# A change to a kernel

A Trainium2 kernel in raw Bass. Each change is traced through the code before it is run; then its result is given, and at the end why.

## The inputs

The reference program's inputs, by name, type and shape:

~~~text
L0_attn_x: float32 [4, 1024, 128]
L0_attn_Wqkv: float32 [128, 384]
L0_attn_Wo: float32 [128, 128]
L0_attn_conv_w: float32 [128, 7]
L0_ffn_gate_W: float32 [128, 8]
L0_ffn_W1: float32 [8, 128, 64]
L0_ffn_b1: float32 [8, 64]
L0_ffn_W2: float32 [8, 64, 128]
L0_ffn_b2: float32 [8, 128]
L0_ffn_Ws1: float32 [128, 64]
L0_ffn_bs1: float32 [64]
L0_ffn_Ws2: float32 [64, 128]
L0_ffn_bs2: float32 [128]
L0_ffn_route_scale: float32 []
~~~

## The kernel

This version passes the check below. Parts that the changes do not touch are left out, as marked.

~~~python
from contextlib import ExitStack
import numpy as np
import concourse.bass as bass
from concourse import mybir
F32 = mybir.dt.float32
BF16 = mybir.dt.bfloat16
ALU = mybir.AluOpType
ACT = mybir.ActivationFunctionType
AX_X = mybir.AxisListType.X
P = 128
HEADS = 8
HD = P // HEADS
TAPS = 7
EXPERTS = 8
HID = 64
T = 1024
NT = T // P
HALF = 512
TPH = HALF // P
EPS = 1e-5
BIG = 3.0e38
PRE = 512
VPRE = 64
LOW = -1
TERMS = [128, 512, 256, 0, 1, 2, 4, 8, 16, 32, 64, LOW]
NM = len(TERMS)
M_LOW = TERMS.index(LOW)
M_128 = TERMS.index(128)
M_TILES = TERMS.index(512)
M_SHIFT = TERMS.index(1)
SHIFTS = TERMS[M_SHIFT:M_LOW]
NV = M_LOW
SLOTS, QUADS = 3, 4
TERM_BUFS = 4
WARM_UP = 20
FIRST_FILL_SUM, FIRST_FILL_X, FIRST_FILL_TERMS = 20, 40, 10
FILL_FRONT = 5
FILL_LAST = 10
CH = 5
N_DMA = 16
SHIFT_ROWS = 112
N_SHIFT_DMA = 16 * sum(3 if P - off > SHIFT_ROWS else 2 for off in SHIFTS)
N_PSA_FULL, N_PSA_FREE = 16, 14
PSA_V_TOK, PSA_FK_TOK, PSA_SCORES, PSA_SCORES_T, PSA_X, PSA_K, PSA_Q, PSA_V = range(8)
PSA_AHEAD = 2 * 4
N_PRODUCTS = (4, 8, 11)
N_SOFTMAX_STEPS = 11
N_FIRST_STEPS = 4
N_SUMS, N_SIDE = 4, 2
N_FRONT = 3
N_HIDDEN = 4
X3, C4, LOGITS = range(N_FRONT)
N_GATE_STEPS = 24
LAST_BANKS = (0, 1, 2, 3, 0, 1, 2, 0)
LAST_GATE_STEPS = (12, 15, 18, 21)
def upto(b, per_batch, n):
    return b * per_batch + n
def filled(b, use, half):
    return upto(b, N_PSA_FULL, PSA_AHEAD + 2 * use + half + 1)
def psF_bank(u, use):
    return upto(u, N_FRONT + N_HIDDEN, use) % 2
def freed(b, use, half):
    return upto(b, N_PSA_FREE, PSA_AHEAD + 2 * (use - (use > PSA_SCORES_T)) + half + 1)
class Chain:
    def __init__(self, sem, per_batch):
        self.sem, self.per_batch = sem, per_batch
    def start(self, eng, b):
        self.eng, self.b, self.n = eng, b, 0
    def __call__(self, ins):
        self.n += 1
        ins.then_inc(self.sem, 1)
        self.eng.wait_ge(self.sem, upto(self.b, self.per_batch, self.n))
    def done(self):
        assert self.n == self.per_batch, (self.n, self.per_batch)
def block_kernel(nc, x, Wqkv, Wo, conv_w, gate_W, W1, b1, W2, b2, Ws1, bs1, Ws2, bs2, route_scale, out):
    B = x.shape[0]
    x_tok = x.rearrange("b (j p) c -> b p j c", p=P)
    out_tok = out.rearrange("b (j p) c -> b p j c", p=P)
    with ExitStack() as ctx:
        def sb(name, shape, dt=F32):
            return ctx.enter_context(nc.sbuf_tensor(name, shape, dt))
        def psum(name, shape, dt=F32):
            return ctx.enter_context(nc.psum_tensor(name, shape, dt))
        def sem(name):
            return ctx.enter_context(nc.semaphore(name))
        ctx.enter_context(nc.allow_non_contiguous_dma(reason="small bias vectors"))
        ident = sb("ident", [P, P])
        identb = sb("identb", [P, P], BF16)
        head_sel = sb("head_sel", [P, HEADS])
        head_mask = sb("head_mask", [P, P])
        slot_sel = sb("slot_sel", [P, SLOTS, 32])
        ksum_sel = sb("ksum_sel", [P, 32])
        mask = sb("mask", [P, NT, NM, HEADS])
        first_pref = sb("first_pref", [P, TPH, EXPERTS])
        gate_sel = sb("gate_sel", [24, 4, P], BF16)
        table_load = sb("table_load", [P, 1])
        neg_half = sb("neg_half", [P, NT])
        wqkv = sb("wqkv", [P, 3 * P])
        wo = sb("wo", [P, P])
        cw = sb("cw", [P, TAPS])
        w1 = sb("w1", [P, CH * P])
        w2 = sb("w2", [P, CH, P])
        b1c = sb("b1c", [P, 4])
        bs1c = sb("bs1c", [P, 1])
        rscale = sb("rscale", [P, 1])
        row_mean = sb("row_mean", [P, 1 + CH])
        x_in = sb("x_in", [P, NT, P])
        x_res = sb("x_res", [P, NT, P])
        xn = sb("xn", [P, NT, P])
        x2 = sb("x2", [P, NT, P])
        xn3 = sb("xn3", [P, NT, P])
        fk_tok = sb("fk_tok", [P, NT, P])
        v_tok = sb("v_tok", [P, NT, P])
# ... lines 114 to 154 left out
        psA = psum("psA", [P, 2, HALF])
        psG = psum("psG", [P, 2, HALF])
        psH = psum("psH", [P, HALF])
        psY = psum("psY", [P, HALF])
        psF = psum("psF", [P, 2, HALF])
# ... lines 160 to 185 left out
        front_full, front_free = sem("front_full"), sem("front_free")
        hidden_full, hidden_free = sem("hidden_full"), sem("hidden_free")
        gates_turned, shared_ready = sem("gates_turned"), sem("shared_ready")
        gate_spread, gated = sem("gate_spread"), sem("gated")
        gate_step, gT_ready, experts_summed = sem("gate_step"), sem("gT_ready"), sem("experts_summed")
        ss4_ready, out_scaled, x2_added = sem("ss4_ready"), sem("out_scaled"), sem("x2_added")
# ... lines 192 to 194 left out
        def bank(tile):
            return tile // TPH, bass.ts(tile % TPH, P)
        def first_bank(use, half):
            return {PSA_K: psA, PSA_Q: psF, PSA_V: psG, PSA_FK_TOK: psF}[use][:, half, :]
        def first_count(use, half):
            return 7 + half if use == PSA_V else 3 + 2 * half + (use == PSA_Q)
        def first_tap(tap):
            return (convT[0][:], tapT[0][:], tapT[1][:], tapT[2][:], gate_shared[:], x3T[:], hid[:, 0, :])[tap]
        def tap_home(b, tap):
            return (convT[b % 2], tapT[0], tapT[1], tapT[2], kexp, qexp, fkT)[tap][:]
        def product(eng, s, q, t0=0, t1=T):
            off = TERMS[SLOTS * q + s]
            t0 = max(t0, HALF if off == 512 else 0)
            return eng.tensor_tensor(prods[:, QUADS * (s % 2) + q, t0:t1], qT[:, t0:t1],
                                     kT[:, PRE - off + t0:PRE - off + t1], ALU.mult)
        def x2_of(u):
            return x2[:] if u < 2 * B - 2 else qexp[:].rearrange("p (j c) -> p j c", c=P)
        def front(u, use):
            if u < 2 * B - 1:
                return psF[:, psF_bank(u, use), :]
            return psY[:] if use == C4 else psH[:]
        def last_chunk(u, c):
            return N_HIDDEN * (u - (2 * B - 2)) + c
        def hidden_bank(u, c):
            if u < 2 * B - 2:
                return psF[:, psF_bank(u, N_FRONT + c), :]
            return (psF[:, 0, :], psF[:, 1, :], psY[:], psA[:, 0, :])[LAST_BANKS[last_chunk(u, c)]]
        def attended(half):
            return psH[:] if half else psY[:]
        def outputs(u):
            if u < 2 * B - 3:
                return psG[:, 0, :] if u % 2 else psY[:]
            return psY[:] if u == 2 * B - 1 else psA[:, u % 2, :]
        def output_tile(u, n):
            return (psH if u == 2 * B - 1 and n >= TPH // 2 else outputs(u))[:, bass.ts(n, P)]
        def end_parts(u):
            return [range(0, TPH // 2), range(TPH // 2, TPH)] if u == 2 * B - 1 else [range(TPH)]
        def turned_gates(u):
            return (psG[0:24, 1, :] if u < 2 * B - 1 else psH[0:24, :]).bitcast(BF16)[:, 0:HALF]
        block = ctx.enter_context(nc.Block())
        @block.sync
        def _(sp):
# ... lines 237 to 263 left out
            def load_residual(b):
                sp.wait_ge(x2_ready, upto(b, NT, 0))
                sp.dma_start(x_res[:], x_tok[b]).then_inc(x_res_ld, 16)
# ... lines 267 to 274 left out
            def store(u):
                for part in end_parts(u):
                    if u % 2 == 0 and u < 2 * B - 2:
                        sp.wait_ge(x2_added, upto(u // 2, N_DMA, N_DMA))
                    elif u % 2 == 0:
# ... lines 280 to 298 left out
        N_FFN_LD = 16 * 12
        @block.gpsimd
        def _(pool):
# ... lines 302 to 340 left out
            def add_first(into, tap, signal):
                nc.gpsimd.dma_start(first_tap(into), first_tap(tap), accum_op=ALU.add).then_inc(signal, N_DMA)
            def first_conv_pairs():
                for pair in range(2):
                    pool.wait_ge(first_taps, 2 * pair + 2)
                    add_first(2 * pair, 2 * pair + 1, first_pairs[pair])
                pool.wait_ge(first_taps, 6)
                add_first(4, 5, first_pairs[2])
            def first_conv_sums():
                pool.wait_ge(first_pairs[0], N_DMA)
                pool.wait_ge(first_pairs[1], N_DMA)
                add_first(0, 2, first_sums[0])
                pool.wait_ge(first_taps, TAPS)
                pool.wait_ge(first_pairs[2], N_DMA)
                add_first(4, 6, first_sums[1])
# ... lines 356 to 366 left out
            def rstd_of(var, src, scale, rstd, step, value, cols):
                nc.gpsimd.tensor_scalar(var[:, cols], src, scale, EPS, ALU.mult, ALU.add).then_inc(step, 1)
                pool.wait_ge(step, value)
                return nc.gpsimd.tensor_tensor(rstd[:, cols], var[:, cols], neg_half[:, cols], ALU.pow)
            def first_rstds():
                for half in range(2):
                    cols = slice(half * TPH, (half + 1) * TPH)
                    pool.wait_ge(first_var, half + 1)
                    nc.gpsimd.tensor_tensor(rstd1[:, cols], var1[:, cols], neg_half[:, cols],
                                            ALU.pow).then_inc(first_rstd, 1)
# ... lines 377 to 384 left out
            def add_tap(b, into, tap, added):
                nc.gpsimd.dma_start(tap_home(b, into), tap_home(b, tap), accum_op=ALU.add).then_inc(added, N_DMA)
            def sum_taps_first(b):
                pool.wait_ge(tap_scaled, upto(b - 1, TAPS, 4))
                add_tap(b, 0, 1, sums_added)
                add_tap(b, 2, 3, side_added)
            def sum_taps_second(b):
                pool.wait_ge(tap_scaled, upto(b - 1, TAPS, 6))
                pool.wait_ge(sums_added, N_DMA * upto(b - 1, N_SUMS, 1))
                add_tap(b, 0, 4, sums_added)
                pool.wait_ge(side_added, N_DMA * upto(b - 1, N_SIDE, 1))
                add_tap(b, 2, 5, side_added)
            def sum_taps_third(b):
                pool.wait_ge(tap_scaled, upto(b - 1, TAPS, 7))
                pool.wait_ge(sums_added, N_DMA * upto(b - 1, N_SUMS, 2))
                add_tap(b, 0, 6, sums_added)
# ... lines 401 to 403 left out
            def ln2(u):
                pool.wait_ge(ss2_ready, u + 1)
                cols = slice(u % 2 * TPH, (u % 2 + 1) * TPH)
                rstd_of(var2, ss2[:, cols], 1.0 / P, rstd2, ln2_step, u + 1, cols).then_inc(ln2_ready, 1)
# ... lines 408 to 421 left out
            def add_residual(u):
                tiles = slice(0, TPH)
                pool.wait_ge(out_scaled, u // 2 + 1)
                nc.gpsimd.dma_start(y_out[:, tiles, :], x2[:, tiles, :], accum_op=ALU.add).then_inc(x2_added, N_DMA)
# ... lines 426 to 430 left out
            for b in range(B + 1):
                attn, ffn, more = b < B, b >= 1, b < B - 1
                u0, u1 = 2 * b - 2, 2 * b - 1
                if attn:
                    if more:
                        ln1(b + 1)
                    if b >= 2:
# ... lines 438 to 456 left out
        def _(act):
            def copy(dst, src):
                return nc.scalar.activation(dst, src, ACT.Copy)
            def evacuate(b, use, half, dst):
                act.wait_ge(psA_full, filled(b, use, half))
                copy(dst, psA[:, half, :]).then_inc(psA_free, 1)
            def normalise1(b, tiles=range(NT)):
                act.wait_ge(ln1_ready, upto(b - 1, 1, 1))
                act.wait_ge(psA_free, freed(b - 2, PSA_X, 1))
                for j in tiles:
                    nc.scalar.activation(xn[:, j, :], x_in[:, j, :], ACT.Identity, bias=nmr1[:, j:j + 1],
                                         scale=rstd1[:, j:j + 1]).then_inc(xn_ready, 1)
# ... lines 469 to 474 left out
            def first_evacuate(use, half, dst):
                act.wait_ge(psA_full, first_count(use, half))
                copy(dst, first_bank(use, half)).then_inc(psA_free, 3 if (use, half) == (PSA_K, 0) else 1)
# ... lines 478 to 483 left out
            def scale_first_taps(taps):
                for tap in taps:
# ... lines 486 to 489 left out
                    nc.scalar.activation(first_tap(tap), vT[:, VPRE - tap:VPRE - tap + T], ACT.Copy,
                                         scale=cw[:, TAPS - 1 - tap:TAPS - tap]).then_inc(first_taps, 1)
            def evacuate_x(b):
                if b >= 2:
                    act.wait_ge(y_ready, upto(b - 1, 2, 0))
                for half in range(2):
                    evacuate(b - 1, PSA_X, half, xnT[b % 2][:, bass.ts(half, HALF)])
            def evacuate_k(b):
                for half in range(2):
                    evacuate(b - 1, PSA_K, half, kT[:, PRE + half * HALF:PRE + (half + 1) * HALF])
            def evacuate_q(b):
                for half in range(2):
                    evacuate(b - 1, PSA_Q, half, qT[:, bass.ts(half, HALF)])
            def evacuate_v(b):
                for half in range(2):
                    evacuate(b - 1, PSA_V, half, vT[:, VPRE + half * HALF:VPRE + (half + 1) * HALF])
            def scale_taps(b, taps):
                for tap in taps:
                    if tap == 0:
                        act.wait_ge(psA_free, freed(b - 1, PSA_V, 1))
                        if b == 1:
                            act.wait_ge(first_sums[2], N_DMA)
                        else:
                            act.wait_ge(hT_ready, upto(b - 1, 2, 0))
                    elif tap == 4:
                        act.wait_ge(fk_ready, upto(b, 1, 1))
                    elif tap == 5:
                        act.wait_ge(fq_ready, upto(b, 1, 1))
                    elif tap == 6:
                        act.wait_ge(psA_full, filled(b, PSA_FK_TOK, 1))
                    nc.scalar.activation(tap_home(b, tap), vT[:, VPRE - tap:VPRE - tap + T], ACT.Copy,
                                         scale=cw[:, TAPS - 1 - tap:TAPS - tap]).then_inc(tap_scaled, 1)
            def key_parts(b):
                act.wait_ge(psA_free, freed(b - 1, PSA_Q, 1))
# ... lines 524 to 527 left out
            def query_parts(b):
                nc.scalar.activation(qexp[:], qT[:], ACT.Exp)
                act.wait_ge(low_used, b)
                nc.scalar.activation(fqT[:], qT[:], ACT.Relu).then_inc(q_feat, 1)
            def token_major_v(b):
                act.wait_ge(terms_ready, upto(b, NT, 0))
                for half in range(2):
                    evacuate(b, PSA_V_TOK, half, v_tok[:, half * TPH:(half + 1) * TPH, :].rearrange("p j c -> p (j c)"))
            def token_major_fk(b):
                for half in range(2):
                    act.wait_ge(psA_full, filled(b, PSA_FK_TOK, half))
                    copy(fk_tok[:, half * TPH:(half + 1) * TPH, :].rearrange("p j c -> p (j c)"),
                         psA[:, half, :] if b else first_bank(PSA_FK_TOK, half)).then_inc(psA_free, 1)
            def scores(b):
                for half in range(2):
                    evacuate(b, PSA_SCORES, half, scoresT[:, bass.ts(half, HALF)])
            def exponentials(b):
                act.wait_ge(logit_ready, upto(b, 1, 1))
                nc.scalar.activation(prob[:], prob[:], ACT.Exp, scale=float(HD) ** -0.5).then_inc(prob_ready, 1)
            def unit_tiles(u):
                return range(u % 2 * TPH, (u % 2 + 1) * TPH)
            def half_cols(u):
                return bass.ts(u % 2, HALF)
            def norm2(u):
                act.wait_ge(y_ready, u + 1)
                for n, j in enumerate(unit_tiles(u)):
                    last = nc.scalar.activation(squares[:, j, :], attended(u % 2)[:, bass.ts(n, P)], ACT.Square,
                                                accum_out=ss2[:, j:j + 1])
                last.then_inc(ss2_ready, 1)
            def norm3_squares(u):
                for n, j in enumerate(unit_tiles(u)):
                    act.wait_ge(x2_ready, upto(u, TPH, n + 1))
                    last = nc.scalar.activation(squares[:, j, :], x2_of(u)[:, j, :], ACT.Square,
                                                bias=neg_mean[:, u // 2 % 3, j:j + 1], accum_out=ss3[:, j:j + 1])
                last.then_inc(ss3_ready, 1)
            def normalise3(u):
                act.wait_ge(ln3_ready, u + 1)
                for j in unit_tiles(u):
                    last = nc.scalar.activation(xn3[:, j, :], x2_of(u)[:, j, :], ACT.Identity, bias=nmr3[:, j:j + 1],
                                                scale=rstd3[:, j:j + 1])
                last.then_inc(xn3_ready, 1)
            def evacuate_x3(u):
                act.wait_ge(front_full, upto(u, N_FRONT, 1))
                copy(x3T[:, half_cols(u)], front(u, X3)).then_inc(front_free, 1)
            def evacuate_shared(u):
                act.wait_ge(front_full, upto(u, N_FRONT, 2))
                copy(gate_shared[:, half_cols(u)], front(u, C4)).then_inc(front_free, 1)
            def gate_logits(u):
                act.wait_ge(front_full, upto(u, N_FRONT, 3))
                if u:
                    act.wait_ge(gate_step, upto(u - 1, N_GATE_STEPS, 1))
                nc.scalar.activation(gexp[:], front(u, LOGITS)[:, 0:TPH * EXPERTS].rearrange("p (j e) -> p j e", e=EXPERTS),
                                     ACT.Exp, scale=-1.0).then_inc(front_free, 1)
            def hidden(u, chunks):
                if u == 0:
                    act.wait_ge(ffn_ld, N_FFN_LD)
                for c in chunks:
                    act.wait_ge(hidden_full, upto(u, N_HIDDEN, c + 1))
                    nc.scalar.activation(hid[:, c, half_cols(u)], hidden_bank(u, c), ACT.Gelu,
                                         bias=b1c[:, c:c + 1]).then_inc(hidden_free, 1)
            def shared_hidden(u):
                nc.scalar.activation(hid[HID:P, 4, half_cols(u)], gate_shared[HID:P, half_cols(u)], ACT.Gelu,
                                     bias=bs1c[HID:P, :]).then_inc(shared_ready, 1)
            def gates_expert_major(u):
                act.wait_ge(gates_turned, u + 1)
                copy(gT[:, u % 2, :], turned_gates(u)).then_inc(gT_ready, 1)
            def gate_rows(u):
                act.wait_ge(gT_ready, u + 1)
                copy(hid[0:24, 4, half_cols(u)], gT[:, u % 2, :]).then_inc(shared_ready, 1)
            def norm4(u):
                kept = squares if u == 2 * B - 2 else squares4
                if u == 2 * B - 1:
                    act.wait_ge(ln4_step, u - 1)
                for i, part in enumerate(end_parts(u)):
                    act.wait_ge(experts_summed, u + 1 + i)
                    for n in part:
                        j = unit_tiles(u)[n]
                        last = nc.scalar.activation(kept[:, n, :], output_tile(u, n), ACT.Square,
                                                    accum_out=ss4[:, j:j + 1])
                    last.then_inc(ss4_ready, 1)
            def scale_outputs(u):
                if u >= 2:
                    act.wait_ge(out_stored[0], upto(u // 2, N_DMA, 0))
                act.wait_ge(ln4_ready, u + 1)
                for j in range(TPH):
                    last = nc.scalar.activation(y_out[:, j, :], outputs(u)[:, bass.ts(j, P)], ACT.Copy,
                                                scale=rstd4[:, j:j + 1])
                last.then_inc(out_scaled, 1)
            first_normalise()
            first_evacuations()
            key_parts(0)
            token_major_v(0)
            query_parts(0)
            token_major_fk(0)
            scale_first_taps(range(0, 4))
            for b in range(B + 1):
                attn, ffn, more = b < B, b >= 1, b < B - 1
                u0, u1 = 2 * b - 2, 2 * b - 1
                if attn:
                    if ffn:
                        gate_logits(u0)
                        scale_taps(b, range(4, 6))
                        if more:
                            normalise1(b + 1, range(0, TPH))
                        norm3_squares(u1)
                    scores(b)
                    if b == 0:
                        scale_first_taps(range(4, TAPS))
                    if ffn:
                        if more:
                            normalise1(b + 1, range(TPH, NT))
                        hidden(u0, range(0, 2))
                        gates_expert_major(u0)
                        gate_rows(u0)
                        hidden(u0, range(2, 4))
                        shared_hidden(u0)
                    exponentials(b)
                    if b == 0:
                        normalise1(b + 1)
                    if more:
                        evacuate_x(b + 1)
                    if ffn:
                        normalise3(u1)
                        evacuate_x3(u1)
                        scale_taps(b, range(6, TAPS))
                        evacuate_shared(u1)
                        gate_logits(u1)
                    if more:
                        evacuate_k(b + 1)
                    if ffn:
                        hidden(u1, range(0, 2))
                        norm4(u0)
                    if more:
                        evacuate_q(b + 1)
                    if ffn:
                        scale_outputs(u0)
                        hidden(u1, range(2, 4))
                        shared_hidden(u1)
                        gates_expert_major(u1)
                        gate_rows(u1)
                    if more:
                        key_parts(b + 1)
                        query_parts(b + 1)
                        norm2(2 * b)
                        norm3_squares(2 * b)
                        norm2(2 * b + 1)
                        normalise3(2 * b)
                        evacuate_v(b + 1)
                        scale_taps(b + 1, range(0, 1))
                        token_major_v(b + 1)
                        evacuate_x3(2 * b)
                        scale_taps(b + 1, range(1, 2))
                        token_major_fk(b + 1)
                        evacuate_shared(2 * b)
                        scale_taps(b + 1, range(2, 3))
                        if ffn:
                            norm4(u1)
                        scale_taps(b + 1, range(3, 4))
                    else:
                        norm2(2 * b)
                        norm3_squares(2 * b)
                        nc.scalar.activation(table_load[:], neg_half[:, 0:1], ACT.Exp)
                        norm2(2 * b + 1)
                        normalise3(2 * b)
                else:
                    evacuate_x3(u0)
                    norm3_squares(u1)
                    evacuate_shared(u0)
                    gate_logits(u0)
                    normalise3(u1)
                    evacuate_x3(u1)
                    evacuate_shared(u1)
                    gate_logits(u1)
                    shared_hidden(u0)
                    gates_expert_major(u0)
                    hidden(u0, range(0, 4))
                    gate_rows(u0)
                    hidden(u1, range(0, 4))
                    gates_expert_major(u1)
                    shared_hidden(u1)
                    gate_rows(u1)
                    norm4(u0 - 1)
                    norm4(u0)
                    norm4(u1)
        @block.vector
        def _(dve):
            nc.vector.memset(w1[:, 4 * P:5 * P], 0.0).then_inc(w_zeroed, 1)
            nc.vector.memset(w2[:, 4, :], 0.0).then_inc(w_zeroed, 1)
            nc.vector.memset(hid[0:32, 4, :], 1.0)
            nc.vector.memset(hid[32:HID, 4, :], 0.0)
            nc.vector.memset(ksum_sel[:], 0.0).then_inc(zeros_set, 1)
            def first_norm():
                first_chain.start(dve, 0)
                for half in range(2):
                    dve.wait_ge(first_ld[half], N_DMA)
                    tiles = range(half * TPH, (half + 1) * TPH)
                    cols = slice(half * TPH, (half + 1) * TPH)
                    for j in tiles:
                        last = nc.vector.bn_stats(bn[:, j, :], x_in[:, j, :])
                    first_chain(last)
# ... lines 728 to 768 left out
            def key_features(b):
                dve.wait_ge(k_feat, upto(b, 1, 1))
                nc.vector.scalar_tensor_tensor(out=fkT[:], in0=kexp[:], scalar=1.0, in1=fkT[:], op0=ALU.min,
                                               op1=ALU.add, accum_out=ksum[:]).then_inc(fk_ready, 1)
            def query_features(b):
                dve.wait_ge(q_feat, upto(b, 1, 1))
                nc.vector.scalar_tensor_tensor(out=fqT[:], in0=qexp[:], scalar=1.0, in1=fqT[:], op0=ALU.min,
                                               op1=ALU.add).then_inc(fq_ready, 1)
            def products(b, s, some=range(QUADS), beside=lambda n: None):
                if s == 0 and b:
                    dve.wait_ge(psA_free, freed(b - 1, PSA_Q, 1))
                if s == 1:
# ... lines 781 to 783 left out
                mine = [q for q in range(QUADS) if TERMS[SLOTS * q + s] != LOW]
                if b == 0 and s == 0:
                    dve.wait_ge(psA_free, first_count(PSA_Q, 0))
                    for q in mine:
                        product(nc.vector, s, q, 0, HALF)
                    dve.wait_ge(psA_free, first_count(PSA_Q, 1))
                for n, q in enumerate(mine[some.start:some.stop]):
                    ins = product(nc.vector, s, q, HALF if b == 0 and s == 0 else 0, T)
                    ins.then_inc(prod_ready, 1)
                    beside(n)
            def linear_state(b, beside):
                dve.wait_ge(fk_ready, upto(b, 1, 1))
                nc.vector.tensor_scalar(ksum_sel[:, 16:16 + HEADS], head_sel[:], ksum[:], None, ALU.mult)
                beside(0)
                dve.wait_ge(kv_summed, upto(b, 1, 1))
                nc.vector.tensor_tensor(kv[:], psY[:, 0:P], head_mask[:], ALU.mult).then_inc(kv_ready, 1)
                beside(1)
# ... lines 801 to 840 left out
            def weigh(b, j, beside):
# ... lines 842 to 846 left out
                def term(m0, m1, src):
                    w = prob[:, j, m0:m1, :].unsqueeze(3).to_broadcast([P, m1 - m0, HEADS, HD])
                    dst = terms[:, j % TERM_BUFS, m0:m1, :].rearrange("p m (h d) -> p m h d", d=HD)
                    return nc.vector.tensor_tensor(dst, src.rearrange("p m (h d) -> p m h d", d=HD), w, ALU.mult)
# ... lines 851 to 859 left out
                beside(2)
            def add_conv(b, half):
                dve.wait_ge(terms_summed, upto(b, NT, TPH * (half + 1)))
                if b:
                    dve.wait_ge(sums_added, N_DMA * upto(b - 1, N_SUMS, N_SUMS))
                else:
                    dve.wait_ge(first_sums[2], N_DMA)
                cols = bass.ts(half, HALF)
                nc.vector.tensor_tensor(hT[:, cols], psH[:], convT[b % 2][:, cols], ALU.add).then_inc(hT_ready, 1)
            def residual(u, beside=lambda n: None):
                b, half = u // 2, u % 2
                dve.wait_ge(x_res_ld, upto(b, N_DMA, 16))
                dve.wait_ge(ln2_ready, u + 1)
                if 0 < b < B - 1 and half:
                    dve.wait_ge(out_ready[1], upto(b, TPH, 0))
                elif 0 < b < B - 1:
                    dve.wait_ge(x2_added, upto(b, N_DMA, 0))
                for j in range(half * TPH, (half + 1) * TPH):
                    nc.vector.scalar_tensor_tensor(out=x2_of(u)[:, j, :], in0=attended(half)[:, bass.ts(j % TPH, P)],
                                                   scalar=rstd2[:, j:j + 1],
                                                   in1=x_res[:, j, :], op0=ALU.mult, op1=ALU.add).then_inc(x2_ready, 1)
                    beside(j % TPH)
# ... lines 882 to 887 left out
                def spread(t):
                    return t.unsqueeze(2).to_broadcast(bc)
# ... lines 890 to 939 left out
                    elif n == 21:
                        ins = copy(gparts[:, :, 1, :], rest)
                    elif n == 22:
                        ins = tt(cand, rest, gparts[:, :, 1, :], ALU.subtract)
                    else:
                        ins = copy(gparts[:, :, 2, :], cand)
                    ins.then_inc(gate_step, 1)
            def gate_hidden(u, chunks):
                cols = bass.ts(u % 2, HALF)
                for c in chunks:
                    dve.wait_ge(gate_spread, upto(u, 4, c + 1))
                    if u % 2 == 0 or u == 2 * B - 1:
                        dve.wait_ge(hidden_free, upto(u, N_HIDDEN, c + 1))
                    nc.vector.tensor_tensor(hid[:, c, cols], hid[:, c, cols], psG[:, c % 2, :],
                                            ALU.mult).then_inc(gated, 1)
            def finish(u):
                if u >= 2:
                    dve.wait_ge(out_stored[u % 2], upto(u // 2, N_DMA, 0))
                for i, part in enumerate(end_parts(u)):
                    dve.wait_ge(ln4_ready, u + 1 + i)
                    for n in part:
                        j = u % 2 * TPH + n
                        nc.vector.scalar_tensor_tensor(out=y_out[:, j, :], in0=output_tile(u, n), scalar=rstd4[:, j:j + 1],
                                                       in1=x2_of(u)[:, j, :], op0=ALU.mult,
                                                       op1=ALU.add).then_inc(out_ready[u % 2], 1)
            first_norm()
            dve.wait_ge(consts_ready, 1)
            dve.wait_ge(zeros_set, 1)
            for b in range(B + 1):
                attn, ffn, more = b < B, b >= 1, b < B - 1
                u0, u1 = 2 * b - 2, 2 * b - 1
                def gate_step_of(u, first):
                    def beside(n):
                        if ffn and n >= 0:
                            gates(u, (first + n,))
                    return beside
                if attn:
                    products(b, 0)
                    if b == 0:
                        products(b, 1)
                        key_features(0)
                    query_features(b)
                    if b:
                        products(b, 1)
                        if more:
                            stats(b + 1)
                    products(b, 2, range(0, 1))
                    products(b, 2, range(1, 3), gate_step_of(u0, 0))
                    linear_state(b, gate_step_of(u0, 2))
                    if b == 0:
                        stats(b + 1)
                        centre_weights()
                        dve.wait_ge(consts_ready, 2)
                    if b >= 2:
                        finish(u0 - 1)
                    if ffn:
                        residual(u1)
                        gates(u0, range(4, 24))
                    softmax_logits(b)
                    if ffn:
                        gate_hidden(u0, range(0, 2))
                    weigh_low(b)
                    if ffn:
                        gate_hidden(u0, range(2, 4))
                    softmax_weights(b)
                    for j in range(NT):
                        def two_gate_steps(n):
                            if ffn and 1 <= j <= TPH:
                                gates(u1, range(2 * (3 * (j - 1) + n), 2 * (3 * (j - 1) + n + 1)))
                        weigh(b, j, two_gate_steps)
                        if ffn:
                            if j in (6, 7):
                                gate_hidden(u1, range(2 * (j - 6), 2 * (j - 5)))
                        if j == TPH:
                            add_conv(b, 0)
                    residual(2 * b)
                    add_conv(b, 1)
                    if more:
                        key_features(b + 1)
                else:
                    residual(u1)
                    gates(u0, range(0, 24))
                    done = 0
                    for c, step in enumerate(LAST_GATE_STEPS):
                        gates(u1, range(done, step))
                        gate_hidden(u0, (c,))
                        done = step
                    gates(u1, range(done, N_GATE_STEPS))
                    gate_hidden(u1, range(0, 4))
                    finish(u0 - 1)
                    finish(u0)
                    finish(u1)
        @block.tensor
        def _(pe):
            def claim_psA(b, use, half):
                if use == PSA_X:
                    if b >= 0:
                        pe.wait_ge(scores_read, upto(b, 2, half + 1))
                elif use == PSA_SCORES and b == 0:
                    pe.wait_ge(psA_free, freed(b, PSA_V_TOK, half))
                elif use == PSA_V_TOK:
                    pe.wait_ge(psA_free, freed(b - 1, PSA_V, half))
                else:
                    pe.wait_ge(psA_free, freed(b, use - 1, half))
            def turn(b, use, src):
                for j in range(NT):
                    h, cols = bank(j)
                    if j % TPH == 0 and use == PSA_X and b < 0:
                        pe.wait_ge(first_xn[h], 1)
                    if b == 0 and use == PSA_FK_TOK:
                        dst = first_bank(use, h)
                    else:
                        dst = psA[:, h, :]
                        if j % TPH == 0:
                            claim_psA(b, use, h)
                    ins = pe.transpose(dst[:, cols], src(j), ident[:])
                    if j % TPH == TPH - 1:
                        ins.then_inc(psA_full, 1)
            def project(b, use, part):
                for half in range(2):
                    claim_psA(b, use, half)
                    pe.matmul(psA[:, half, :], wqkv[:, bass.ts(part, P)], xnT[(b + 1) % 2][:, bass.ts(half, HALF)],
                              start=True, stop=True).then_inc(psA_full, 1)
            def turn_x(b):
                if b:
                    pe.wait_ge(xn_ready, upto(b - 1, NT, NT))
                turn(b - 1, PSA_X, lambda j: xn[:, j, :])
            def first_projection(use, part, half):
                ins = pe.matmul(first_bank(use, half), wqkv[:, bass.ts(part, P)], xnT[0][:, bass.ts(half, HALF)],
                                start=True, stop=True)
                ins.then_inc(psA_full, 1)
            def first_projections():
                for half in range(2):
                    pe.wait_ge(first_turned, half + 1)
                    first_projection(PSA_K, 1, half)
                    first_projection(PSA_Q, 0, half)
                for half in range(2):
                    first_projection(PSA_V, 2, half)
            def project_k(b):
                project(b - 1, PSA_K, 1)
            def project_q(b):
                project(b - 1, PSA_Q, 0)
            def project_v(b):
                project(b - 1, PSA_V, 2)
            def token_major_v(b):
                turn(b, PSA_V_TOK, lambda j: vT[:, VPRE + j * P:VPRE + (j + 1) * P])
            def token_major_fk(b):
                pe.wait_ge(fk_ready, upto(b, 1, 1))
                turn(b, PSA_FK_TOK, lambda j: fkT[:, bass.ts(j, P)])
            def linear_state(b, first):
                if not first:
                    pe.wait_ge(x2_ready, upto(b, NT, -TPH))
                pe.wait_ge(psA_free, freed(b, PSA_FK_TOK, 1))
                for j in range(NT):
                    ins = pe.matmul(psY[:, 0:P], fk_tok[:, j, :], v_tok[:, j, :], start=(j == 0), stop=(j == NT - 1))
                ins.then_inc(kv_summed, 1)
            def sum_heads(b, s):
                pe.wait_ge(prod_ready, upto(b, N_PRODUCTS[2], N_PRODUCTS[s]))
                if s == 2:
                    pe.wait_ge(fq_ready, upto(b, 1, 1))
                    pe.wait_ge(kv_ready, upto(b, 1, 1))
                for half in range(2):
                    if s == 0:
                        claim_psA(b, PSA_SCORES, half)
                    cols = bass.ts(half, HALF)
                    for q in range(QUADS):
                        off = TERMS[SLOTS * q + s]
                        none = off == 512 and half == 0
                        if none:
                            continue
                        low = off == LOW
                        ins = pe.matmul(psA[32 * q:32 * q + 32, half, :], ksum_sel[:] if low else slot_sel[:, s, :],
                                        fqT[:, cols] if low else prods[:, QUADS * (s % 2) + q, cols],
                                        start=(s == 0), stop=(s == 2))
                    if s == 2:
                        ins.then_inc(psA_full, 1)
                if s < 2:
                    ins.then_inc(group_summed, 1)
            def turn_scores(b):
                turn(b, PSA_SCORES_T, lambda j: scoresT[:, bass.ts(j, P)])
            def low(b):
                pe.wait_ge(kv_ready, b + 1)
                if b:
                    pe.wait_ge(x2_ready, upto(b, NT, 0))
                for j in range(NT):
                    dst = (psY if j // TPH else psH)[:, bass.ts(j % TPH, P)]
                    ins = pe.matmul(dst, fqT[:, bass.ts(j, P)], kv[:], start=True, stop=True)
                ins.then_inc(low_ready, 1)
            def sum_terms(b, j):
                pe.wait_ge(terms_ready, upto(b, NT, j + 1))
                if j == 0:
                    pe.wait_ge(low_used, b + 1)
                elif j == TPH:
                    pe.wait_ge(hT_ready, upto(b, 2, 1))
                dst = psH[:, bass.ts(j % TPH, P)]
                pe.matmul(dst, low_terms[:, j, :], ident[:], is_transpose=True, start=True, stop=False)
                live = [m for m in range(NV) if TERMS[m] < P or TERMS[m] // P <= j]
                for m in live:
                    ins = pe.matmul(dst, terms[:, j % TERM_BUFS, m, :], ident[:], is_transpose=True,
                                    start=False, stop=(m == live[-1]))
                ins.then_inc(terms_summed, 1)
            def output(b, half):
                pe.wait_ge(hT_ready, upto(b, 2, half + 1))
                if b and not half:
                    pe.wait_ge(out_scaled, b)
                for j in range(TPH * half, TPH * (half + 1)):
                    dst = attended(half)[:, bass.ts(j % TPH, P)]
                    pe.matmul(dst, hT[:, bass.ts(j, P)], wo[:], start=True, stop=False)
                    ins = pe.matmul(dst, xnT[b % 2][:, bass.ts(j, P)], ident[:], is_transpose=True, start=False, stop=True)
                ins.then_inc(y_ready, 1)
            def unit_tiles(u):
                return range(u % 2 * TPH, (u % 2 + 1) * TPH)
            def half_cols(u):
                return bass.ts(u % 2, HALF)
            def turn_x3(u):
                if u == 2 * B - 1:
                    pe.wait_ge(front_free, upto(u, N_FRONT, 0))
                elif u:
                    pe.wait_ge(hidden_free, upto(u, N_HIDDEN, -1))
                pe.wait_ge(xn3_ready, u + 1)
                for n, j in enumerate(unit_tiles(u)):
                    ins = pe.transpose(front(u, X3)[:, bass.ts(n, P)], xn3[:, j, :], ident[:])
                ins.then_inc(front_full, 1)
            def gate_logits(u):
                if 0 < u < 2 * B - 1:
                    pe.wait_ge(hidden_free, upto(u, N_HIDDEN, 0))
                pe.wait_ge(front_free, upto(u, N_FRONT, 1))
                pe.matmul(front(u, C4), w1[:, 4 * P:5 * P], x3T[:, half_cols(u)], start=True, stop=True).then_inc(front_full, 1)
            def turn_logits(u):
                pe.wait_ge(front_free, upto(u, N_FRONT, 2))
                for n, j in enumerate(unit_tiles(u)):
                    ins = pe.transpose(front(u, LOGITS)[:, bass.ts(n, EXPERTS)], gate_shared[0:EXPERTS, bass.ts(j, P)],
                                       ident[0:EXPERTS, 0:EXPERTS])
                ins.then_inc(front_full, 1)
            def hidden(u, chunks):
                for c in chunks:
                    k = last_chunk(u, c)
                    if k in (2, 3):
                        pe.wait_ge(front_free, upto(u + 1, N_FRONT, 2))
                    elif k > 3:
                        before = max(i for i in range(k) if LAST_BANKS[i] == LAST_BANKS[k])
                        pe.wait_ge(hidden_free, upto(2 * B - 2, N_HIDDEN, before + 1))
                    elif k >= 0:
                        pe.wait_ge(front_free, upto(u, N_FRONT, N_FRONT - k))
                    elif c >= 2:
                        pe.wait_ge(hidden_free, upto(u, N_HIDDEN, c - 1))
                    else:
                        pe.wait_ge(front_free, upto(u, N_FRONT, c + 2))
                    pe.matmul(hidden_bank(u, c), w1[:, bass.ts(c, P)], x3T[:, half_cols(u)],
                              start=True, stop=True).then_inc(hidden_full, 1)
            def gates_expert_major(u):
                if 0 < u < 2 * B - 1:
                    pe.wait_ge(gated, upto(u, 4, 0))
                pe.wait_ge(gate_step, upto(u, N_GATE_STEPS, N_GATE_STEPS))
                dst = turned_gates(u)
                for n in range(TPH):
                    ins = pe.transpose(dst[:, bass.ts(n, P)], gparts[:, n].rearrange("p a e -> p (a e)"), identb[:])
                ins.then_inc(gates_turned, 1)
            def spread_gates(u, chunks):
                for c in chunks:
                    if c == 0 and u == 0:
                        pe.wait_ge(consts_ready, 3)
                    if c == 0 and u % 2 == 0 and 0 < u < 2 * B - 2:
                        pe.wait_ge(out_ready[1], upto(u // 2, TPH, 0))
                    if c < 2:
                        pe.wait_ge(gT_ready, u + 1)
                    if c >= 2 or u == 2 * B - 1:
                        pe.wait_ge(gated, upto(u, 4, c - 1))
                    pe.matmul(psG[:, c % 2, :], gate_sel[:, c, :], gT[:, u % 2, :], start=True, stop=True).then_inc(gate_spread, 1)
            def experts_out(u, tiles=range(TPH)):
                if u >= 2 * B - 3:
                    pe.wait_ge(scores_read, 2 * B)
                elif u % 2 == 0:
                    pe.wait_ge(low_used, u // 2 + 2)
                pe.wait_ge(hidden_free, upto(u, N_HIDDEN, 4))
                pe.wait_ge(shared_ready, upto(u, 2, 2))
                for n in tiles:
                    j = u % 2 * TPH + n
                    for c in (CH - 1, *range(CH - 1)):
                        if n == tiles[0] and c < CH - 1:
                            pe.wait_ge(gated, upto(u, 4, c + 1))
                        ins = pe.matmul(output_tile(u, n), hid[:, c, bass.ts(j, P)], w2[:, c, :],
                                        start=(c == CH - 1), stop=(c == CH - 2))
                    if n in [part[-1] for part in end_parts(u)]:
                        ins.then_inc(experts_summed, 1)
            def keep_busy(n, bank=psH):
                for k in range(n):
                    pe.transpose(bank[:, bass.ts(k % TPH, P)], ident[:], ident[:])
            pe.wait_ge(ident_ready, 1)
            keep_busy(WARM_UP, psG[:, 0, :])
            pe.wait_ge(wqkv_ld, 16)
            turn_x(0)
            first_projections()
            for b in range(B + 1):
                attn, ffn, more = b < B, b >= 1, b < B - 1
                u0, u1 = 2 * b - 2, 2 * b - 1
                if attn:
                    if b == 0:
                        token_major_v(b)
                        pe.wait_ge(consts_ready, 1)
                    sum_heads(b, 0)
                    if b == 0:
                        token_major_fk(b)
                        sum_heads(b, 1)
                    if ffn:
                        turn_logits(u0)
                    linear_state(b, b == 0)
                    if b:
                        sum_heads(b, 1)
                    else:
                        keep_busy(FIRST_FILL_SUM, psG[:, 1, :])
                    sum_heads(b, 2)
                    if ffn:
                        hidden(u0, range(0, 2))
                    turn_scores(b)
                    if ffn:
                        gates_expert_major(u0)
                    low(b)
                    if b == 0:
                        pe.wait_ge(w_centred, 1)
                        keep_busy(FIRST_FILL_X, psG[:, 1, :])
                    if ffn:
                        hidden(u0, (2,))
                        spread_gates(u0, range(0, 2))
                        hidden(u0, (3,))
                    if more:
                        turn_x(b + 1)
                    if not more:
                        pe.wait_ge(scores_read, 2 * B)
                        keep_busy(FILL_LAST, psA[:, 0, :])
                    if ffn:
                        spread_gates(u0, range(2, 4))
                    if more:
                        project_k(b + 1)
                    else:
                        keep_busy(FILL_LAST, psA[:, 0, :])
                    if ffn:
                        turn_x3(u1)
                        experts_out(u0, (0,))
                        gate_logits(u1)
                        experts_out(u0, (1,))
                        turn_logits(u1)
                        experts_out(u0, range(2, TPH))
                        hidden(u1, range(0, 2))
                    if b == 0:
                        project_q(b + 1)
                        keep_busy(FIRST_FILL_TERMS, psG[:, 1, :])
                    for j in range(NT):
                        if ffn:
                            if j == 2:
                                hidden(u1, range(2, 4))
                            if j == 4:
                                gates_expert_major(u1)
                            if j in (5, 7):
                                spread_gates(u1, range(j - 5, j - 3))
                        if more and j == 1 and b:
                            project_q(b + 1)
                        sum_terms(b, j)
                        if j == TPH:
                            output(b, 0)
                    output(b, 1)
                    if more:
                        project_v(b + 1)
                        if ffn:
                            experts_out(u1, range(0, 2))
                        token_major_v(b + 1)
                        turn_x3(2 * b)
                        if ffn:
                            experts_out(u1, range(2, 3))
                        token_major_fk(b + 1)
                        gate_logits(2 * b)
                    if ffn:
                        experts_out(u1, range(TPH - 1, TPH) if more else range(TPH - 1))
                else:
                    spare = psA[:, 0, :]
                    turn_x3(u0)
                    experts_out(u0 - 1, range(TPH - 1, TPH))
                    gate_logits(u0)
                    keep_busy(FILL_FRONT, spare)
                    turn_logits(u0)
                    hidden(u0, range(0, 2))
                    turn_x3(u1)
                    keep_busy(FILL_FRONT, spare)
                    gate_logits(u1)
                    keep_busy(FILL_FRONT, spare)
                    turn_logits(u1)
                    hidden(u0, range(2, 4))
                    gates_expert_major(u0)
                    spread_gates(u0, range(0, 2))
                    hidden(u1, (0,))
                    spread_gates(u0, (2,))
                    hidden(u1, (1,))
                    spread_gates(u0, (3,))
                    hidden(u1, range(2, 4))
                    gates_expert_major(u1)
                    experts_out(u0, (0,))
                    spread_gates(u1, range(0, 2))
                    experts_out(u0, (1,))
                    spread_gates(u1, (2,))
                    experts_out(u0, (2,))
                    spread_gates(u1, (3,))
                    experts_out(u0, (3,))
                    experts_out(u1)
_INS = ['L0_attn_x', 'L0_attn_Wqkv', 'L0_attn_Wo', 'L0_attn_conv_w', 'L0_ffn_gate_W', 'L0_ffn_W1', 'L0_ffn_b1',
        'L0_ffn_W2', 'L0_ffn_b2', 'L0_ffn_Ws1', 'L0_ffn_bs1', 'L0_ffn_Ws2', 'L0_ffn_bs2', 'L0_ffn_route_scale']
def kernel(**inputs):
    import concourse.bacc as bacc
    from concourse.bass_utils import run_bass_kernel_spmd
    nc = bacc.Bacc("TRN2", target_bir_lowering=False, num_devices=1)
    arrays, args = {}, []
    for name in _INS:
        a = np.ascontiguousarray(inputs[name])
        if a.ndim == 0:
            a = a.reshape(1)
        arrays[name] = a
        args.append(nc.dram_tensor(name, a.shape, mybir.dt.from_np(a.dtype), kind="ExternalInput").ap())
    shape = inputs['L0_attn_x'].shape
    args.append(nc.dram_tensor("out", shape, F32, kind="ExternalOutput").ap())
    block_kernel(nc, *args)
    r = run_bass_kernel_spmd(nc, [arrays], core_ids=[0])
    return r.results[0]["out"]
~~~

## The check

Each version is built for the chip and then run in the instruction-level simulator with its race detector on. The run must end, and the outputs must be finite and agree with the reference within bounds. A version can fail by a data race, a semaphore race, a deadlock, NaN or inf, wrong values, a read of memory that it has not written, or a refusal by the build. The simulator fills memory that was never written with NaN and refuses most reads of bytes that still belong to an earlier tile.

## Change 1, to the kernel above

~~~diff
--- before.py
+++ after.py
@@ -35,7 +35,7 @@
 WARM_UP = 20
 FIRST_FILL_SUM, FIRST_FILL_X, FIRST_FILL_TERMS = 20, 40, 10
 FILL_FRONT = 5
-FILL_LAST = 10
+FILL_LAST, FILL_K, FILL_OUT = 12, 18, 14
 CH = 5
 N_DMA = 16
 SHIFT_ROWS = 112
@@ -626,7 +626,7 @@
                 if attn:
                     if ffn:
                         gate_logits(u0)
-                        scale_taps(b, range(4, 6))
+                        scale_taps(b, range(4, TAPS))
                         if more:
                             normalise1(b + 1, range(0, TPH))
                         norm3_squares(u1)
@@ -649,7 +649,6 @@
                     if ffn:
                         normalise3(u1)
                         evacuate_x3(u1)
-                        scale_taps(b, range(6, TAPS))
                         evacuate_shared(u1)
                         gate_logits(u1)
                     if more:
@@ -1012,8 +1011,8 @@
                                 gate_hidden(u1, range(2 * (j - 6), 2 * (j - 5)))
                         if j == TPH:
                             add_conv(b, 0)
+                    add_conv(b, 1)
                     residual(2 * b)
-                    add_conv(b, 1)
                     if more:
                         key_features(b + 1)
                 else:
@@ -1243,6 +1242,8 @@
                         sum_heads(b, 1)
                     if ffn:
                         turn_logits(u0)
+                        if b >= 2:
+                            experts_out(u0 - 1, range(TPH - 1, TPH))
                     linear_state(b, b == 0)
                     if b:
                         sum_heads(b, 1)
@@ -1252,9 +1253,9 @@
                     if ffn:
                         hidden(u0, range(0, 2))
                     turn_scores(b)
+                    low(b)
                     if ffn:
                         gates_expert_major(u0)
-                    low(b)
                     if b == 0:
                         pe.wait_ge(w_centred, 1)
                         keep_busy(FIRST_FILL_X, psG[:, 1, :])
@@ -1269,6 +1270,8 @@
                         keep_busy(FILL_LAST, psA[:, 0, :])
                     if ffn:
                         spread_gates(u0, range(2, 4))
+                    if more and ffn:
+                        keep_busy(FILL_K, front(u1, X3))
                     if more:
                         project_k(b + 1)
                     else:
@@ -1297,6 +1300,9 @@
                         sum_terms(b, j)
                         if j == TPH:
                             output(b, 0)
+                    if ffn:
+                        pe.wait_ge(gated, upto(u1, 4, 4))
+                    keep_busy(FILL_OUT, psG[:, 1, :])
                     output(b, 1)
                     if more:
                         project_v(b + 1)
@@ -1308,8 +1314,8 @@
                             experts_out(u1, range(2, 3))
                         token_major_fk(b + 1)
                         gate_logits(2 * b)
-                    if ffn:
-                        experts_out(u1, range(TPH - 1, TPH) if more else range(TPH - 1))
+                    elif ffn:
+                        experts_out(u1, range(TPH - 1))
                 else:
                     spare = psA[:, 0, :]
                     turn_x3(u0)
~~~

### Trace

1. The hunks, in order.
- Constants: `FILL_LAST` goes 10 to 12. `FILL_K=18` and `FILL_OUT=14` are new.
- ScalarE: tap 6 (target fkT) moves ahead of `normalise1`, `norm3_squares(u1)` and `scores(b)`.
- VectorE: `add_conv(b, 1)` (reads psH, increments hT_ready) now precedes `residual(2 * b)` (reads psY, increments x2_ready).
- TensorE: tile 3 of odd units moves from the end of iteration b to after `turn_logits` of b+1.
- TensorE: `low(b)` (psH, psY) goes before `gates_expert_major(u0)` (psG bank 1).
- TensorE: `keep_busy(FILL_K, front(u1, X3))` is added on psF before `project_k`.
- TensorE: a gated wait and `keep_busy(FILL_OUT, psG[:, 1, :])` are added before `output(b, 1)`.
- TensorE: the trailing `experts_out` becomes `elif ffn`.

2. Tap 6: is fkT still needed when it is overwritten? The branch waits `act.wait_ge(psA_full, filled(b, PSA_FK_TOK, 1))`. That increment sits on the last transpose that reads fkT, so the readers are finished. The source vT is rewritten by `evacuate_v(b + 1)`, behind a `psA_full` wait on `project_v(b + 1)`, which TensorE issues after `output(b, 1)` has waited for `add_conv(b, 1)` and so for the tap sums. The count still rises 4, 5, 6, 7 in tap order. The `key_parts` waits are left out, but the tap write only moves earlier. Closed.

3. VectorE swap: did hT_ready stand in for x2_ready anywhere? `output(b, 1)` writes `attended(1)`, which is psH, while `residual(2b)` reads psY. For b < B - 1 the next psY writer is `linear_state(b+1)`, which waits x2_ready at 8(b+1)-4 = 8b+4. That is exactly the four tiles of residual(2b). `turn_x3(2b)` waits xn3_ready. `add_conv(b, 1)` waits terms_summed 8b+8, which TensorE reaches without residual(2b). No cycle appears.

4. Moved expert tile. Coverage with b=1: unit 1 does tiles 0, 1, 2, and b=2 does tile 3 (`u0 - 1` = 1). At b=B-1, unit 2B-5 gets tile 3, then unit 2B-3 gets `range(TPH - 1)`. The final branch does its tile 3. Each tile runs once.

5. Can ScalarE's `norm4(u1)`, which waits experts_summed, now block TensorE from reaching tile 3? TensorE first needs `sum_heads(b+1, 0)`. Its psA claim is satisfied by `token_major_fk(b+1)`, and its products need `evacuate_q(b+1)`. It also needs `turn_logits(2b)`, with front_free from `evacuate_shared(2b)`. All of those ScalarE calls precede `norm4(u1)`. VectorE reaches `products(b+1, 0)` after residual(2b) and key_features(b+1), which rely on norm2, norm3 and key_parts work also issued earlier. `finish(u0 - 1)` comes after products(b+1, 0) on VectorE, so it does not hold them back. GpSimd's ln4 is left out. No deadlock is found on the printed lines.

6. Does tile 3 still find its operands? It reads hid columns of j=7. The next writers are `hidden(u1)`, `shared_hidden(u1)` and `gate_rows(u1)` of the new iteration. ScalarE reaches them after waiting hidden_full, and TensorE issues those matmuls later. For psG bank 0, `spread_gates(u0)` at c=0 waits `out_ready[1]` at 4(b-1), so the odd output is finished first. For b=2 that value is 4, the four tiles of unit 1. Intact.

7. `low(b)` earlier: it waits kv_ready b+1 and x2_ready 8b. VectorE issues `residual(u1)` before `gates(u0, range(4, 24))`, so neither wait depends on turned gates. psH and psY have been read out by then.

8. FILL_OUT: psG bank 1 last held the spread of chunk 3 of u1. `pe.wait_ge(gated, upto(u1, 4, 4))` covers its VectorE read. VectorE issues gate_hidden(u1, 2..3) at j=7, before add_conv(b, 1), so the wait can end. At b=0, bank 1 held the V half, whose evacuation precedes the token-major turns. The same engine writes the bank next.

9. FILL_K: which bank is it? `psF_bank(u1, 0)` = 7*u1 % 2. For b=1, u1=1, so this is bank 1. For any odd u1 it is bank 1. The last users of psF in u0=0: chunk 0 is use 3, bank 1; chunk 1 is use 4, bank 0; chunk 2 is use 5, bank 1; chunk 3 is use 6, bank 0. So `front(u1, X3)` is the bank holding hidden chunk 2 of u0, which ScalarE reads through `nc.scalar.activation(hid[:, c, half_cols(u)], hidden_bank(u, c), ACT.Gelu` and then increments hidden_free to 4*u0+3.

10. Is that read ordered before the fill? Besides `consts_ready` 3, TensorE waits after issuing chunk 2, for b=1:
- `hidden(u0, (3,))` waits hidden_free 2 (chunk 1).
- `spread_gates` c=0 and c=1 wait gT_ready 1. ScalarE does `gates_expert_major(u0)` before `hidden(u0, range(2, 4))`, so this says nothing about chunk 2.
- `turn_x(2)` waits xn_ready 8 and scores_read. normalise1 is issued before the Gelus; scores_read comes from the VectorE softmax code, partly left out.
- `spread_gates` c=2 waits gated 1 and c=3 waits gated 2.

11. Does gated 2 carry hidden_free 3 by way of VectorE? `gate_hidden(u0, range(0, 2))` waits `hidden_free, upto(u, N_HIDDEN, c + 1)`, at most 2 for c=1. Chunk 2's wait belongs to `gate_hidden(u0, range(2, 4))`, which raises gated to 3 afterwards. TensorE first waits gated 3 inside `experts_out(u0, (0,))`, after the fill. The psA_free wait from evacuate_x(b+1) is in project_k, also after it. The original protector is in `turn_x3(u1)`: `pe.wait_ge(hidden_free, upto(u, N_HIDDEN, -1))`, value 3, and it too comes after the fill. The hidden part of softmax_logits would have to wait on a post-Gelu event to order this, and no printed line shows that.

12. Consequence: 18 transposes write psF bank 1 while ScalarE may still be reading chunk 2 from it. The Trainium skill's PSUM page says TensorE writing and ScalarE reading one bank and quadrant together raises a collision, and that accesses must be guarded by bank. Even if timing usually lets the Gelu finish first, the pair is unordered. The fill runs when `more and ffn`, so b=1 to B-2. Branches such as `0 < b < B - 1` indicate B of at least 3.

13. FILL_LAST=12 adds two transposes on psA bank 0 at each place. Both follow the `scores_read, 2 * B` wait, so nothing new is exposed.

14. Weighing: counts, tile coverage and progress hold. The one open access is FILL_K on psF bank 1 against ScalarE's Gelu of chunk 2, missing the hidden_free value of 3. A race detector should report it at b=1, ahead of any effect on values. The forecast is a data race.

Verdict before the run: it fails with a data race (chance of passing: 12 in 100).

### Result

The version failed with a data race.

~~~text
PsumBankConflict: PSUM bank conflict (core 0): PE WRITE(psF) and the earlier Activation READ(psF) both use PSUM bank 7, partitions 0-31, and nothing orders them: the earlier instruction is Activation instruction #97 and engine PE is only synchronized with Activation instructions through #95.
Prior Instruction I-640 : ACT Activation wait:S[hidden_full]>=3 out=[dt.float32@hid_set+2048:[[5120, 128], [1, 512]]] in=[dt.float32@psF_set+512:[[1024, 128], [1, 512]], dt.float32@b1c_set+2:[[4, 128], [1, 1]], 1, 0] func=ActivationFunctionType.Gelu  update:S[hidden_free]++1
Current Instruction I-2582 :  PE Matmult out=[dt.float32@psF_set+512:[[1024, 128], [1, 128]]] in=[dt.float32@ident_set:[[128, 128], [1, 128]], dt.float32@ident_set:[[128, 128], [1, 128]]] start_tensor_calc=True stop_tensor_calc=True is_transpose=True tile_size=(128, 128) tile_position=(0, 0) 
~~~

## Trying a fix

Steps 9 to 12 found this fault. The message confirms it: the Gelu of `psF_set+512`, Activation #97, waits `hidden_full` 3, while TensorE is synchronized only through #95. `keep_busy(FILL_K, front(u1, X3))` needs `hidden_free` at `upto(u1, N_HIDDEN, -1)`, 3 for b=1, before its first transpose.

~~~diff
--- before.py
+++ after.py
@@ -1272,4 +1272,5 @@
                         spread_gates(u0, range(2, 4))
                     if more and ffn:
+                        pe.wait_ge(hidden_free, upto(u1, N_HIDDEN, -1))
                         keep_busy(FILL_K, front(u1, X3))
                     if more:
~~~

The wait makes the chunk 2 Gelu finish before the fill overwrites its bank; u1 is odd at every such fill, so the bank and count agree. TensorE has already issued chunks 2 and 3 and the turned gates, and ScalarE reaches that Gelu without `project_k`, so no deadlock is expected. No increment is added. The remaining risk is a hidden fault in the moved expert tile or the GpSimd order, which rests partly on left-out lines. Chance of passing: 88 in 100.

The patched version passed the check.

The run confirms that the added wait cures the fault: chunk 2's Gelu now comes before the fill, and no further fault showed. The patched version was not run on a chip. It gives up any overlap of that Gelu with the fill, and keeps the whole change. `project_k` already waited for `evacuate_x(b + 1)`, which ScalarE issues after that Gelu. The expert tile move was not tested alone. The forecast's worry about GpSimd order was a guess at left-out lines.

## Why change 1 failed

The rule is in the message and in the Trainium skill's PSUM page: a TensorE write and a ScalarE read of one bank and quadrant must be ordered. Before the change, the next write of this bank was `turn_x3(u1)`, behind its own hidden_free wait. On a chip an overlap raises PSUM_COLLISION and can corrupt the read; whether it would overlap there is not run.

The trace in hindsight. Steps 9 to 11 decided it. Step 10 is false in "`turn_x(2)` waits xn_ready 8": `upto(b - 1, NT, NT)` with b=2 is 8 + 8 = 16. Its conclusion stands, since both halves of `normalise1(2)` are issued before chunk 2's Gelu. Steps 10 and 11 left scores_read open because part of the softmax code is left out; the message settles that nothing ordered that Gelu before the fill. Step 12 inferred B of at least 3 from branches; the fill at u0=0 having run confirms it. Steps 2 and 5 also lean on left-out `key_parts` and ln4 lines; the patched version keeps those moves and passes in the simulator.

To carry over. When a filler write is put ahead of the real first write of a shared PSUM bank, check that the filler is itself ordered after the bank's last reader, here by putting the hidden_free wait that guards the real write before the filler as well.
